# A change to a kernel

A Trainium2 kernel in Tile for eight cores. Each change is traced through the code before it is run; then its result is given, and at the end why.

## The inputs

From the reference program:

~~~python
kernel_name = 'mk_adj_ffn_d1_adj_256_b664ec'
~~~

The reference program's inputs, by name, type and shape, before any split over the cores:

~~~text
x: bfloat16 [3327, 256]
adj: bfloat16 [3327, 3327]
L0_gnn_W: bfloat16 [256, 256]
L0_gnn_We: bfloat16 [8, 1]
L0_gnn_be: bfloat16 [8]
L0_gnn_a_src: bfloat16 [8, 32]
L0_gnn_a_dst: bfloat16 [8, 32]
L0_gnn_Wr: bfloat16 [256, 256]
L0_gnn_br: bfloat16 [256]
L0_ffn_ln1_w: bfloat16 [256]
L0_ffn_ln2_w: bfloat16 [256]
L0_ffn_wq: bfloat16 [256, 256]
L0_ffn_wk: bfloat16 [128, 256]
L0_ffn_wv: bfloat16 [128, 256]
L0_ffn_wo: bfloat16 [256, 256]
L0_ffn_router_w: bfloat16 [8, 256]
L0_ffn_w1: bfloat16 [8, 682, 256]
L0_ffn_w2: bfloat16 [8, 256, 682]
L0_ffn_w3: bfloat16 [8, 682, 256]
~~~

## The kernel

This version passes the check below. Parts that the changes do not touch are left out, as marked.

~~~python
import ml_dtypes
import numpy as np
from concourse import mybir, bass
import concourse.tile as tile
F32, F16, BF16 = mybir.dt.float32, mybir.dt.float16, mybir.dt.bfloat16
U16, U32 = mybir.dt.uint16, mybir.dt.uint32
ALU = mybir.AluOpType
ACT = mybir.ActivationFunctionType
AX = mybir.AxisListType
N, NPAD, M, P, T, C = 3327, 3328, 416, 104, 4, 256
KS = 6
K1 = KS + 1
# ... lines 13 to 15 left out
CAP = 160
GROUPS = [list(range(8))]
# ... lines 18 to 22 left out
def _rope_const():
# ... lines 24 to 26 left out
    for c in range(8):
# ... lines 28 to 30 left out
        for hf in range(2):
            out[c, hf * 64:hf * 64 + 32, 0] = cs
            out[c, hf * 64 + 32:hf * 64 + 64, 0] = cs
            out[c, hf * 64:hf * 64 + 32, 1] = -sn
            out[c, hf * 64 + 32:hf * 64 + 64, 1] = sn
# ... lines 36 to 44 left out
def kernel(tc, ins, outs):
# ... lines 46 to 50 left out
    V, S, G, PE, SY = nc.vector, nc.scalar, nc.gpsimd, nc.tensor, nc.sync
# ... lines 52 to 67 left out
    from contextlib import ExitStack
    with ExitStack() as st:
# ... lines 70 to 73 left out
        xt = ct("xt", [P, T, C], BF16)
        xv = x[0:3320, :].rearrange("(m r) c -> r m c", r=8)
        SY.dma_start(out=xt[:, 0:3, :], in_=xv[bass.ds(pid, 1), 0:312, :].rearrange("o (t p) c -> (o p) t c", p=P))
        SY.dma_start(out=xt[0:103, 3, :], in_=xv[bass.ds(pid, 1), 312:415, :].rearrange("o p c -> (o p) c"))
        SY.dma_start(out=xt[103:104, 3, :], in_=x[bass.ds(lastr, 1), :])
        wn = ct("n_L0_gnn_W", [128, 2, C], BF16)
        S.dma_start(out=wn[:], in_=ins["L0_gnn_W"][:, :].rearrange("(a p) c -> p a c", p=128))
        cp = ct("cp", [128, 128 + 128 + 2 * NV + 16 + CAP], F32)
        S.dma_start(out=cp[:], in_=cpack_d[:, :])
# ... lines 83 to 87 left out
        S.dma_start(out=asd[:, 0, :], in_=ins["L0_gnn_a_dst"][:, :].flatten().rearrange("(a p) -> p a", p=128))
        S.dma_start(out=asd[:, 1, :], in_=ins["L0_gnn_a_src"][:, :].flatten().rearrange("(a p) -> p a", p=128))
        iot = ct("iot", [P, CAP], F16)
        G.tensor_copy(iot[:], cp[0:P, 272 + 2 * NV:])
        idh = ct("idh", [128, 128], F16)
# ... lines 93 to 95 left out
        idb = ct("idb", [128, 128], BF16)
        V.tensor_copy(idb[:], ident)
# ... lines 98 to 106 left out
        ones_r = ct("ones_r", [1, 128], BF16)
        V.memset(ones_r[:], 1.0)
# ... lines 109 to 123 left out
        xbase = nc.dram_tensor("xbase", [P, T * C], F32)
        x1 = ct("x1", [P, T, C], F32)
        y = ct("y", [P, T, C], F32)
        x2 = ct("x2", [P, T, C], F32)
        fl16 = ct("fl16", [P, T, C], F16)
        msk = ct("msk", [P, T, 8], BF16)
        wts = ct("wts", [P, T, 8], F32)
        hhL = ct("hhL", [128, 2, M], F16)
        hhT = ct("hhT", [128, 2, M], F16)
        wqT = ct("wqT", [128, 2, 4, 2, 64], BF16)
        wqR = ct("wqR", [128, 2, 4, 2, 64], BF16)
        wkT = ct("wkT", [128, 2, 2, 2, 64], BF16)
        wkR = ct("wkR", [128, 2, 2, 2, 64], BF16)
        wvT = ct("wvT", [128, 2, 128], BF16)
        woT = ct("woT", [128, 2, 256], BF16)
        rwT = ct("rwT", [128, 2, 8], F32)
        vaug = ct("vaug", [128, NKT, 2, 192], F16)
        kall = ct("kall", [128, 2, NKT, 8, 16], F16)
        ko = ct("ko", [128, 2, M], F16)
# ... lines 143 to 145 left out
        def rsqrt_act(dst, src, eps, tmp):
            S.activation(tmp, src, ACT.Ln, bias=eps)
            S.activation(dst, tmp, ACT.Exp, scale=-0.5)
        def route(t, yT, pl_, pp_):
            ps = pp_.tile([P, 256], F32, name="pao", tag="pao")
            for g in range(2):
                PE.matmul(ps[:], lhsT=yT[:, g, t * P:(t + 1) * P], rhs=woT[:, g, :], start=(g == 0), stop=(g == 1))
# ... lines 153 to 162 left out
            S.copy(fl16[:, t, :], fl[:])
# ... lines 164 to 170 left out
            for ck in range(2):
                PE.matmul(pl[:], lhsT=flf[:, ck, :], rhs=rwT[:, ck, :], start=(ck == 0), stop=(ck == 1))
# ... lines 173 to 180 left out
            S.activation(ex[:], lg[:], ACT.Exp, bias=sm[:, 0:1], accum_out=sm[:, 1:2])
# ... lines 182 to 186 left out
        def store(fall):
            SY.dma_start(out=out[0:2496, :].rearrange("(t p r) c -> p t (r c)", t=3, p=P), in_=fall[:, 0:3, :, :].rearrange("p t r c -> p t (r c)"))
            S.dma_start(out=out[2496:2496 + 824, :].rearrange("(p r) c -> p (r c)", r=8), in_=fall[0:103, 3, :, :].rearrange("p r c -> p (r c)"))
            S.dma_start(out=out[3320:3327, :].rearrange("(o r) c -> o r c", o=1), in_=fall[103:104, 3, 0:7, :])
        with ExitStack() as sa:
            pa = sa.enter_context(tc.tile_pool(name="pa", bufs=1))
            pk = sa.enter_context(tc.tile_pool(name="pk", bufs=2))
            pp = sa.enter_context(tc.tile_pool(name="ppA", bufs=1, space=bass.MemoryType.PSUM))
            adv = adj[0:3320, :].rearrange("(m r) c -> r m c", r=8)
            adt = [pa.tile([P, NPAD], BF16, name="adt%d" % t, tag="adt", bufs=3) for t in range(T)]
            for t in range(T):
                V.memset(adt[t][:, N:NPAD], 0.0)
            def load_adj(t):
                if t < 3:
                    SY.dma_start(out=adt[t][:, 0:N], in_=adv[bass.ds(pid, 1), t * P:(t + 1) * P, :].rearrange("o p c -> (o p) c"))
                else:
                    SY.dma_start(out=adt[t][0:103, 0:N], in_=adv[bass.ds(pid, 1), 312:415, :].rearrange("o p c -> (o p) c"))
                    SY.dma_start(out=adt[t][103:104, 0:N], in_=adj[bass.ds(lastr, 1), :])
            dmask = pa.tile([P, 8 * P], BF16, name="dmask")
            SY.dma_start(out=dmask[:], in_=dmask_d[bass.ds(pid, 1), :, :].rearrange("o p j -> (o p) j"))
            load_adj(0)
            dgb = pa.tile([P, T], BF16, name="dgb")
            dfl = adj[:, :].flatten()[0:3320 * (N + 1)].rearrange("(m r s) -> r m s", r=8, s=N + 1)
            for t in range(3):
                SY.dma_start(out=dgb[:, t:t + 1], in_=dfl[bass.ds(pid, 1), t * P:(t + 1) * P, 0:1].rearrange("o p s -> (o p) s"))
            SY.dma_start(out=dgb[0:103, 3:4], in_=dfl[bass.ds(pid, 1), 312:415, 0:1].rearrange("o p s -> (o p) s"))
            SY.dma_start(out=dgb[103:104, 3:4], in_=adj[bass.ds(lastr, 1), bass.ds(lastr, 1)])
            beb = ct("beb", [P, 8], BF16)
            SY.dma_start(out=beb[:], in_=ins["L0_gnn_be"][:].unsqueeze(0).to_broadcast([P, 8]))
            load_adj(1)
            web = ct("web", [128, 8], BF16)
            SY.dma_start(out=web[:], in_=ins["L0_gnn_We"][:, :].rearrange("h o -> o h").to_broadcast([128, 8]))
            load_adj(2)
            load_adj(3)
            def load_w(name, rows):
                t = ct("n_" + name, [128, rows // 128, C], BF16)
                SY.dma_start(out=t[:], in_=ins[name][:, :].rearrange("(a p) c -> p a c", p=128))
                return t
            wrn = load_w("L0_gnn_Wr", 256)
            brn = ct("brn", [1, 256], BF16)
            SY.dma_start(out=brn[:], in_=ins["L0_gnn_br"][:].unsqueeze(0))
            lnw = ct("lnw", [128, 2, 2], BF16)
            SY.dma_start(out=lnw[:, 0, :], in_=ins["L0_ffn_ln1_w"][:].rearrange("(a p) -> p a", p=128))
            SY.dma_start(out=lnw[:, 1, :], in_=ins["L0_ffn_ln2_w"][:].rearrange("(a p) -> p a", p=128))
            lnwf = ct("lnwf", [128, 2, 2], F32)
            G.tensor_copy(lnwf[:], lnw[:])
            wqn = load_w("L0_ffn_wq", 256)
            wkn = load_w("L0_ffn_wk", 128)
            wvn = load_w("L0_ffn_wv", 128)
            won = load_w("L0_ffn_wo", 256)
            rwn = ct("rwn", [8, C], BF16)
            SY.dma_start(out=rwn[:], in_=ins["L0_ffn_router_w"][:, :])
            wexp = []
            for wi, nm in ((0, "L0_ffn_w1"), (1, "L0_ffn_w3")):
                w = pwx.tile([128, 6, C], BF16, name="wn%d" % wi)
                SY.dma_start(out=w[:, 0:5, :], in_=ins[nm][0, 0:640, :].rearrange("(a p) c -> p a c", p=128))
                SY.dma_start(out=w[0:42, 5, :], in_=ins[nm][0, 640:682, :])
                wexp.append(w)
            w2 = pwx.tile([128, 2, HID], BF16, name="w2n")
            SY.dma_start(out=w2[:], in_=ins["L0_ffn_w2"][0, :, :].rearrange("(a p) f -> p a f", p=128))
            rope = ct("rope", [128, 2, M], F32)
            SY.dma_start(out=rope[:], in_=rope_d[bass.ds(pid, 1), :, :, :].rearrange("o p a m -> (o p) a m"))
            maskb = ct("maskb", [128, 16], BF16)
            SY.dma_start(out=maskb[:], in_=mask_d[bass.ds(pid, 1), :, :].rearrange("o p a -> (o p) a"))
            lal = ct("lal", [1, M], F32)
            SY.dma_start(out=lal[:], in_=lal_d[bass.ds(pid, 1), :])
            keys = [pa.tile([P, NPAD], U32, name="key%d" % i) for i in range(2)]
            for i in range(2):
                kv16 = keys[i][:].bitcast(U16).rearrange("p (j two) -> p j two", two=2)
                G.iota(kv16[:, :, 0].rearrange("p (m r) -> p m r", r=8), pattern=[[1, M], [M, 8]], base=0, channel_multiplier=0,
                       allow_small_or_imprecise_dtypes=True)
            def transpose_to(dst_fn, src, nchunk, rows=128):
                for a in range(nchunk):
                    for ck in range(2):
# ... lines 261 to 266 stand in the diff
                def f(ps, ck, a):
                    S.copy(dst[:, ck, :].rearrange("p (d h) -> p h d", h=8)[:, a * 4:(a + 1) * 4, :],
                           ps[:].rearrange("p (h d) -> p h d", d=32))
                return f
            def plain_dst(dst):
                def f(ps, ck, a):
                    S.copy(dst[:, ck, a * 128:(a + 1) * 128], ps[:])
                return f
            def dup_transpose(dst, rot, src, nch):
                nh = 2 * nch
                for ck in range(2):
                    ps = pp.tile([128, 2, 128], BF16, name="pdup", tag="ptr", bufs=2)
                    for a in range(nch):
                        PE.transpose(ps[:, a, :], src[:, a, ck * 128:(ck + 1) * 128], idb[:])
                    flat = ps[:, 0:nch, :].rearrange("p a f -> p (a f)")
# ... lines 282 to 291 stand in the diff
                        V.tensor_scalar(ablk[:, a, k * 8:(k + 1) * 8], hsel[:, a, :], asd[:, k, a:a + 1], None, ALU.mult)
                wsd = pa.tile([128, 2, 16], F16, name="wsd")
                for ck in range(2):
                    ps = pp.tile([128, 16], F32, name="pwsd", tag="ptr", bufs=2)
                    for a in range(2):
                        PE.matmul(ps[:], lhsT=wn[:, a, ck * 128:(ck + 1) * 128], rhs=ablk[:, a, :], start=(a == 0), stop=(a == 1))
                    V.tensor_copy(wsd[:, ck, :], ps[:])
                xnT = pa.tile([128, 2, 2, M], F16, name="xnT")
                htab = nc.dram_tensor("htab", [NPAD, 272], U16)
                hrow = pa.tile([P, T, 272], U16, name="hrow")
                pay = pa.tile([P, T, 3, 21], F32, name="pay")
                G.memset(pay[:, :, 1:3, 12:13], 0.0)
                Gts = [pa.tile([128, 2, K1, 272], U16, name="Gt%d" % i) for i in range(2)]
                for i in range(2):
                    G.memset(Gts[i][96:128, :, KS, :], 0)
                mv = pa.tile([P, T, 2], F32, name="mv")
                rs = pa.tile([P, T], F32, name="rs")
                for t in range(T):
                    bs = pk.tile([P, 6], F32, name="bs")
                    V.bn_stats(bs[:], xt[:, t, :])
                    V.bn_aggr(mv[:, t, :], bs[:])
                lt = pa.tile([P, T], F32, name="lt")
                rsqrt_act(rs[:], mv[:, :, 1], eps5[0:P, :], lt[:])
                for t in range(T):
                    xn = pk.tile([P, C], F32, name="xn")
                    V.tensor_scalar(xn[:], xt[:, t, :], mv[:, t, 0:1], rs[:, t:t + 1], ALU.subtract, ALU.mult)
                    ps = pp.tile([128, 2, P], F32, name="pxn", tag="pxn" if t % 2 == 0 else "pst")
# ... lines 319 to 321 left out
                    S.copy(hi, ps[:])
                    V.tensor_tensor(xnT[:, 1, :, t * P:(t + 1) * P], ps[:], hi, ALU.subtract)
                def xn_matmul(ps, rhs, t, start, stop):
                    for i, (hl, ck) in enumerate(((0, 0), (0, 1), (1, 0), (1, 1))):
                        PE.matmul(ps, lhsT=xnT[:, hl, ck, t * P:(t + 1) * P], rhs=rhs[:, ck, :], start=start and i == 0, stop=stop and i == 3)
                for t in range(T):
                    ph = pp.tile([P, 272], F32, name="ph", tag="ph" if t % 2 == 0 else "pn")
                    xn_matmul(ph[:, 0:256], WT, t, True, True)
                    xn_matmul(ph[:, 256:272], wsd, t, True, True)
                    S.copy(hrow[:, t, 0:256].bitcast(F16), ph[:, 0:256])
                    S.copy(hrow[:, t, 256:272].bitcast(F32), ph[:, 256:264])
                    V.tensor_tensor(pay[:, t, :, 13:21], ph[:, 264:272].unsqueeze(1).to_broadcast([P, 3, 8]),
                                    beb[0:P, :].unsqueeze(1).to_broadcast([P, 3, 8]), ALU.add)
# ... lines 335 to 339 left out
            sel = pa.tile([P, T, 3, 128], F32, name="sel")
            G.memset(sel[:, :, 1:3, 0:P], 0.0)
            G.memset(sel[:, :, 0, P:128], 0.0)
            G.tensor_copy(sel[:, :, 0, 0:P], ident[0:P, 0:P].unsqueeze(1).to_broadcast([P, T, P]))
            selb = pa.tile([P, T, 3, 128], BF16, name="selb")
            G.tensor_copy(selb[:, :, 0, :], sel[:, :, 0, :])
            G.memset(selb[:, :, 1:3, 0:P], 0.0)
            selTb = pa.tile([128, T, 2, P], BF16, name="selTb")
            NSEG = 8
            SEG = NPAD // NSEG
            B3 = [128, K1, 8]
# ... lines 351 to 370 stand in the diff
                    for jj in range(0, 6, 3):
                        ps = pp.tile([128, 3, 128], BF16, name="pwt", tag="pv", bufs=2)
                        tot = 0
                        for j in range(jj, jj + 3):
                            o, n = HCH[j]
                            PE.transpose(ps[:, j - jj, 0:n], w[0:n, j, ck * 128:(ck + 1) * 128], idb[0:n, 0:n])
                            tot += n
                        S.copy(dst[:, ck, jj * 128:jj * 128 + tot], ps[:].rearrange("p a b -> p (a b)")[:, 0:tot])
            def weights_c(pp):
                dst = wpk[:, 4 * HID:].rearrange("p (j c) -> p j c", c=C)
                for j in range(6):
                    o, n = HCH[j]
                    ps = pp.tile([128, 256], BF16, name="pw2", tag="pv", bufs=2)
# ... lines 384 to 390 stand in the diff
            ovk = pa.tile([P, T, 2], F32, name="ovk")
            G.tensor_copy(pay[:, :, 0, 12], dgb[:])
            sfin = pa.tile([P, 3, T], F32, name="sfin")
            mvs = pa.tile([P, T, 2], F32, name="mvs")
            def scan(t):
                key = keys[t % 2]
                win = adt[t][:, 8 * P * t:8 * P * (t + 1)]
                if t >= 2:
                    G.tensor_tensor(win, win, dmask[:], ALU.mult)
                else:
                    V.tensor_tensor(win, win, dmask[:], ALU.mult)
                kf = key[:].bitcast(F32)
                for q in range(4):
                    lo, hi = 2 * q * SEG, 2 * (q + 1) * SEG
                    S.copy(key[:, lo:hi].bitcast(BF16).rearrange("p (j two) -> p j two", two=2)[:, :, 1], adt[t][:, lo:hi])
                for sg in range(NSEG):
                    V.max(candk[:, t, sg * 8:(sg + 1) * 8], kf[:, sg * SEG:(sg + 1) * SEG])
                    yield
            def pick(t):
                cand, top = candk[:, t, :], topk[:, t, :, :]
                cand2 = pk.tile([P, NSEG * 8], F32, name="cand2")
                V.max(top[:, 0, :], cand)
                yield
                V.match_replace(cand2[:], top[:, 0, :], cand, -1e30)
                yield
                V.max(top[:, 1, :], cand2[:])
                yield
                ov = ovk[:, t, :]
                hi = top.rearrange("p a b -> p (a b)").bitcast(BF16)
                ovb = pk.tile([P, 2], BF16, name="ovb")
                V.tensor_scalar(ovb[:], hi[:, 2 * KS + 1:4 * KS + 2:2 * KS], 0.0, None, ALU.is_gt)
                ppos = pp.tile([P, 1], F32, name="ppos", tag="psm", bufs=2)
# ... lines 423 to 425 left out
                yield
                V.tensor_copy(ov, ovb[:])
                V.max(top[:, 2, :], cand2[:])
                yield
                tf = top.rearrange("p a b -> p (a b)")[:, 0:3 * KS]
                V.tensor_copy(pay[:, t, :, 0:KS], tf.bitcast(U16).rearrange("p (s k two) -> p s k two", two=2, k=KS)[:, :, :, 0])
                V.tensor_scalar(pay[:, t, :, KS:2 * KS], tf.bitcast(BF16).rearrange("p (s k two) -> p s k two", two=2, k=KS)[:, :, :, 1],
# ... lines 433 to 435 left out
                pv = pp.tile([128, 21], F32, name="pv", tag="psm", bufs=2)
                for i in range(3):
                    PE.matmul(pv[:], lhsT=sel[:, t, i, :], rhs=pay[:, t, i, :], start=(i == 0), stop=(i == 2))
                S.copy(selb[:, t, 1:3, P:128], sel[:, t, 1:3, P:128])
                yield
                V.tensor_scalar(nov[:, t, :], ov, -1.0, 1e30, ALU.add, ALU.mult)
                yield
                yield
                idx = pk.tile([128, KS], U32, name="idx", bufs=T)
                V.tensor_copy(idx[:], pv[:, 0:KS])
                vv = pk.tile([128, K1 + 8], F32, name="vv", bufs=T)
                S.copy(vv[:], pv[:, KS:21])
                vvs[t] = vv
                S.copy(posk[:, t:t + 1], ppos[:])
                for k in range(KS):
                    G.indirect_dma_start(out=Gts[t // 2][:, t % 2, k, :], out_offset=None, in_=htab[:, :],
                                         in_offset=bass.IndirectOffsetOnAxis(ap=idx[:, k:k + 1], axis=0))
                pst = pp.tile([128, 3, P], F32, name="pst", tag="pst")
                for i in range(3):
                    PE.matmul(pst[:, 0, :], lhsT=selb[:, t, i, :], rhs=idb[0:P, 0:P], start=(i == 0), stop=(i == 2))
                for i in range(2):
                    PE.matmul(pst[:, 1 + i, :], lhsT=selb[:, t, 1 + i, :], rhs=idb[0:P, 0:P], start=True, stop=True)
                S.copy(selTb[:, t, :, :], pst[:, 1:3, :])
                S.copy(selT[:, t, :], pst[:, 0, :])
                yield
            def logits(t):
                vv = vvs[t]
                bias = pk.tile([128, K1], F32, name="bias")
                V.tensor_scalar(bias[:], vv[:, 0:K1], 0.0, -1e30, ALU.is_le, ALU.mult)
                z = zb[:, t, :, :]
                V.tensor_tensor(z, vv[:, 0:K1].unsqueeze(2).to_broadcast(B3), web[:].unsqueeze(1).to_broadcast(B3), ALU.mult)
                yield
                V.tensor_tensor(z, z, vv[:, K1:K1 + 8].unsqueeze(1).to_broadcast(B3), ALU.add)
# ... lines 469 to 481 stand in the diff
                z2 = pk.tile(B3, F32, name="z2")
                zf = z2[:].rearrange("p k h -> p (k h)")
                V.tensor_tensor(z2[:], zb[:, t, :, :], Gt[:, :, 256:272].bitcast(F32), ALU.add)
                yield
                V.scalar_tensor_tensor(zf, zf, 0.2, zf, ALU.mult, ALU.max)
                yield
                zm = pk.tile([128, 8], BF16, name="zm")
                V.tensor_reduce(zm[:], z2[:].rearrange("p k h -> p h k"), AX.X, ALU.max)
                pmr = pp.tile([P, 2, 8], F32, name="pmr", tag="psm", bufs=2)
                for i in range(2):
                    PE.matmul(pmr[:, i, :], lhsT=selTb[:, t, i, :], rhs=zm[:], start=True, stop=True)
                yield
                yield
                mt = pk.tile([P, 8], BF16, name="mt")
                V.scalar_tensor_tensor(mt[:], pmr[:, 0, :], nov[:, t, 0:1], zm[0:P, :], ALU.add, ALU.max)
                yield
                V.scalar_tensor_tensor(mt[:], pmr[:, 1, :], nov[:, t, 1:2], mt[:], ALU.add, ALU.max)
                pmt = pp.tile([128, 8], F32, name="pmt", tag="psm", bufs=2)
                for i in range(3):
                    PE.matmul(pmt[:], lhsT=selb[:, t, i, :], rhs=mt[:], start=(i == 0), stop=(i == 2))
# ... lines 502 to 520 stand in the diff
                pn = Gws[t]
                rdn = pk.tile([P, 8], F32, name="rdn")
                V.reciprocal(rdn[:], pn[:, 256:264])
                yield
                xg = pk.tile([P, 256], F32, name="xg")
                V.tensor_tensor(xg[:].rearrange("p (d h) -> p d h", h=8), pn[:, 0:256].rearrange("p (d h) -> p d h", h=8),
                                rdn[:].unsqueeze(1).to_broadcast([P, 32, 8]), ALU.mult)
                yield
                x1v = x1[:, t, :].rearrange("p (h d) -> p d h", h=8)
                V.tensor_tensor(x1v, xg[:].rearrange("p (d h) -> p d h", h=8), x1v, ALU.add)
                yield
                bs = pk.tile([P, 6], F32, name="bs2")
                V.bn_stats(bs[:], x1[:, t, :])
                yield
                V.bn_aggr(mvs[:, t, :], bs[:])
                sc = pk.tile([P, 2], F32, name="sc")
                S.activation(sc[:, 1:2], mvs[:, t, 1:2], ACT.Ln, scale=1.0 + 1e-6, bias=eps11[0:P, :])
                S.activation(sc[:, 0:1], sc[:, 1:2], ACT.Exp, scale=-0.5)
                yield
# ... lines 540 to 546 stand in the diff
                    S.activation(hhT[:, ck, t * P:(t + 1) * P], ps[:, ck, :], ACT.Copy, scale=lnwf[:, 0, ck:ck + 1])
                yield
                yield
                for ck in range(2):
# ... lines 551 to 584 stand in the diff
            G.memset(vaug[:].bitcast(U32), 0x3C003C00)
            S.activation(sfin[:, 1, :], mvs[:, :, 1], ACT.Ln, bias=eps5[0:P, :])
            S.activation(sfin[:, 0, :], sfin[:, 1, :], ACT.Exp, scale=-0.5)
            V.scalar_tensor_tensor(sfin[:, 2, :], mvs[:, :, 0], -1.0, sfin[:, 0, :], ALU.mult, ALU.mult)
            for t in range(T):
                S.activation(y[:, t, :], x1[:, t, :], ACT.Identity, bias=sfin[:, 2, t:t + 1], scale=sfin[:, 0, t:t + 1])
            for t in range(T):
                V.tensor_reduce(flg[0:P, t:t + 1], candk[:, t, :].bitcast(BF16).rearrange("p (s k two) -> p s k two", k=8, two=2)[:, :, 7, 1], AX.X, ALU.max)
                V.tensor_copy(flg[0:P, 4 + t:5 + t], topk[:, t, :, :].rearrange("p a b -> p (a b)").bitcast(BF16)[:, 6 * KS + 1:6 * KS + 2])
                V.tensor_copy(ssk[:, t, :], pay[:, t, 0, 13:21])
            V.tensor_reduce(flg[0:P, 8:12], ovk[:], AX.X, ALU.add)
            V.tensor_tensor(flg[0:P, 8:12], flg[0:P, 8:12], posk[:], ALU.add)
        sw = st.enter_context(ExitStack())
        wall = sw.enter_context(tc.tile_pool(name="pwall", bufs=1)).tile([128, 8, WPK], BF16, name="wall")
        with ExitStack() as sb:
# ... lines 600 to 602 left out
            qa = pb.tile([128, 4, M], F16, name="qa")
            vo = pq.tile([16, NKT, 128], F16, name="vo", bufs=1)
            kraw = pq.tile([128, 8, 2, M], F16, name="kraw", bufs=1)
            vall = pq.tile([128, NKT, 128], F16, name="vall", bufs=1)
            with tc.tile_pool(name="ppB1", bufs=2, space=bass.MemoryType.PSUM) as pp1:
# ... lines 608 to 621 left out
                for g in range(2):
                    proj(wkT, wkR, g, ko[:, g, :], False)
                G.memset(ko[64:65, :, :], -1.0)
                for k0 in range(0, NKT, 4):
                    kn = min(4, NKT - k0)
                    pv = pp1.tile([16, 4, 128], F32, name="pv", tag="pv")
                    for kk in range(kn):
                        for ck in range(2):
                            PE.matmul(pv[:, kk, :], lhsT=hhT[:, ck, (k0 + kk) * 16:(k0 + kk + 1) * 16], rhs=wvT[:, ck, :],
                                      start=(ck == 0), stop=(ck == 1))
                    S.copy(vo[:, k0:k0 + kn, :], pv[:, 0:kn, :])
# ... lines 633 to 644 left out
                for h in range(4):
                    proj(wqT, wqR, h, qa[:, h, :], True)
# ... lines 647 to 656 left out
                for g in range(2):
# ... lines 658 to 663 left out
                    V.scalar_tensor_tensor(lv, lv, 0.5, lal[:].unsqueeze(1).to_broadcast([1, 2, M]), ALU.mult, ALU.add)
                    S.activation(qa[64:65, 2 * g:2 * g + 2, :], lv, ACT.Exp, bias=kr[:, g:g + 1])
            engs = (V.tensor_copy, S.copy, V.tensor_copy, S.copy, V.tensor_copy, G.tensor_copy, V.tensor_copy, S.copy)
# ... lines 667 to 672 left out
            yT = pb.tile([128, 2, M], F16, name="yT")
            with tc.tile_pool(name="ppB2", bufs=3, space=bass.MemoryType.PSUM) as pp2, \
                    tc.tile_pool(name="ppB3", bufs=1, space=bass.MemoryType.PSUM) as pp3:
                def scores(kt, g, dst):
                    n = M - 16 * kt
                    for hh_ in range(2):
# ... lines 679 to 681 left out
                        PE.matmul(d[:, 0:16], lhsT=idb[:], rhs=maskb[:], start=False, stop=True)
                lds = []
                for g in range(2):
                    po = pp3.tile([128, 2, 512], F32, name="po", tag="po")
                    for a in range(NKT // 2):
# ... lines 687 to 689 left out
                        ps = pp2.tile([128, 2, 512], F32, name="ps", tag="ps")
# ... lines 691 to 693 left out
                        S.activation(pt[:], ps[:, :, 0:W2], ACT.Exp, scale=0.125)
# ... lines 695 to 703 left out
                    S.activation(rd[:], ld[:], ACT.Exp, scale=-1.0)
# ... lines 705 to 710 left out
            with tc.tile_pool(name="ppB4", bufs=2, space=bass.MemoryType.PSUM) as pp4:
                for t in range(T):
                    route(t, yT, pw, pp4)
        with ExitStack() as sc_:
            pe_ = sc_.enter_context(tc.tile_pool(name="pe", bufs=1))
            ph_ = sc_.enter_context(tc.tile_pool(name="phx", bufs=2))
            ppc = sc_.enter_context(tc.tile_pool(name="ppC", bufs=1, space=bass.MemoryType.PSUM))
            acc = pe_.tile([P, T, C], F32, name="acc")
            G.tensor_tensor(acc[:], x1[:], x2[:], ALU.add)
# ... lines 720 to 723 left out
            posm = pe_.tile([P, T, 8], F16, name="posm")
# ... lines 725 to 736 left out
            wt16 = pe_.tile([P, T, 8], F16, name="wt16")
            G.tensor_copy(wt16[:], wts[:])
            Sel = pe_.tile([P, 8, T, CAP], F16, name="Sel")
            Selw = pe_.tile([P, 8, T, 128], F16, name="Selw")
            Selx = pe_.tile([P, 2, T, 4, CAP - 128], F16, name="Selx")
            for e in range(8):
                V.tensor_tensor(Sel[:, e, :, :], posm[:, :, e:e + 1].to_broadcast([P, T, CAP]), iot[:].unsqueeze(1).to_broadcast([P, T, CAP]), ALU.is_equal)
                wv = wt16[:, :, e:e + 1]
                G.tensor_tensor(Selw[:, e, :, :], Sel[:, e, :, 0:128], wv.to_broadcast([P, T, 128]), ALU.mult)
                G.tensor_tensor(Selx[:, e // 4, :, e % 4, :], Sel[:, e, :, 128:CAP], wv.to_broadcast([P, T, CAP - 128]), ALU.mult)
# ... lines 747 to 749 left out
            def dispatch(e):
                px = ppc.tile([128, 2, CAP], F32, name="px", tag="px")
                for ck in range(2):
                    for t in range(T):
                        PE.matmul(px[:, ck, :], lhsT=fl16[:, t, ck * 128:(ck + 1) * 128], rhs=Sel[:, e, t, :], start=(t == 0), stop=(t == T - 1))
                xe = ph_.tile([128, 2, CAP], F16, name="xe")
                S.activation(xe[:, 0, :], px[:, 0, :], ACT.Copy, scale=lnwf[:, 1, 0:1])
                V.tensor_scalar(xe[:, 1, :], px[:, 1, :], lnwf[:, 1, 1:2], None, ALU.mult)
                return xe
            def combine(sw, ys, last):
                pc = ppc.tile([128, T, P], F16, name="pc", tag="px")
                for t in range(T):
                    PE.transpose(pc[:, t, :], sw(t), idh[0:P, 0:P])
                cw = ph_.tile([128, T, P], F16, name="cw")
                S.copy(cw[:], pc[:])
# ... lines 765 to 768 left out
            for e in range(8):
# ... lines 770 to 784 left out
                py = ppc.tile([128, 2, C], F32, name="py", tag="py")
# ... lines 786 to 792 left out
                S.copy(ys2[e // 4][32 * k:32 * k + 32, :], py[0:CAP - 128, 1, :])
# ... lines 794 to 798 left out
            pfl = ppc.tile([1, 2, 8], F32, name="pflag", tag="px")
# ... lines 800 to 813 left out
        with tc.If(bad > 0), ExitStack() as sf:
            with tc.tile_pool(name="pf", bufs=1) as pf, tc.tile_pool(name="ppf", bufs=1, space=bass.MemoryType.PSUM) as ppf:
# ... lines 816 to 832 left out
                def load_chunk(i, n, table):
                    V.memset(adjc[:], 0.0)
                    for t in range(3):
                        SY.dma_start(out=adjc[:, t, 0:n], in_=adv2[bass.ds(pid, 1), t * P:(t + 1) * P, bass.ds(i * 128, n)].rearrange("o p c -> (o p) c"))
                    SY.dma_start(out=adjc[0:103, 3, 0:n], in_=adv2[bass.ds(pid, 1), 312:415, bass.ds(i * 128, n)].rearrange("o p c -> (o p) c"))
                    SY.dma_start(out=adjc[103:104, 3, 0:n], in_=adj[bass.ds(lastr, 1), bass.ds(i * 128, n)])
                    for r in range(8):
                        SY.dma_start(out=sdb[:, r * 16:(r + 1) * 16, :], in_=hv[r, bass.ds(i * 16, 16), 256:272].unsqueeze(0).to_broadcast([P, 16, 16]))
                        if table:
                            SY.dma_start(out=hc[r * 16:(r + 1) * 16, :], in_=hv[r, bass.ds(i * 16, 16), :])
                    if table:
                        V.tensor_copy(hcf[:], hc[:, 0:256].bitcast(F16))
                def logits(t):
                    V.tensor_copy(ac[:].rearrange("p (r u) -> p r u", r=8), adjc[:, t, :].rearrange("p (u r) -> p r u", r=8))
                    V.tensor_scalar(ab[:], ac[:], 0.0, -1e30, ALU.is_le, ALU.mult)
                    B = [P, 128, 8]
                    V.tensor_tensor(fz[:], ac[:].unsqueeze(2).to_broadcast(B), web[0:P, :].unsqueeze(1).to_broadcast(B), ALU.mult)
                    V.tensor_tensor(fz[:], fz[:], sdb[:].bitcast(F32), ALU.add)
                    V.tensor_tensor(fz[:], fz[:], ssk[:, t, :].unsqueeze(1).to_broadcast(B), ALU.add)
                    zf = fz[:].rearrange("p q h -> p (q h)")
                    V.scalar_tensor_tensor(zf, zf, 0.2, zf, ALU.mult, ALU.max)
                    V.tensor_tensor(fz[:], fz[:], ab[:].unsqueeze(2).to_broadcast(B), ALU.add)
                def chunk_max(i, n):
                    load_chunk(i, n, False)
                    for t in range(T):
                        logits(t)
                        V.tensor_reduce(fr[:], fz[:].rearrange("p q h -> p h q"), AX.X, ALU.max)
                        V.tensor_tensor(fmax[:, t, :], fmax[:, t, :], fr[:], ALU.max)
                def chunk_sum(i, n):
                    load_chunk(i, n, True)
                    for t in range(T):
                        logits(t)
                        V.tensor_tensor(fz[:], fz[:], fmax[:, t, :].unsqueeze(1).to_broadcast([P, 128, 8]), ALU.subtract)
                        S.activation(fz[:], fz[:], ACT.Exp)
# ... lines 867 to 884 left out
                SY.dma_start(out=x1[:].rearrange("p t c -> p (t c)"), in_=xbase[:, :])
                for t in range(T):
                    fa = fagg[:, t, :].rearrange("p (h d) -> p h d", h=8)
                    V.tensor_tensor(fa, fa, fden[:, t, :].unsqueeze(2).to_broadcast([P, 8, 32]), ALU.mult)
                    V.tensor_tensor(x1[:, t, :], x1[:, t, :], fagg[:, t, :], ALU.add)
                    bs = pf.tile([P, 6], F32, name="fbs")
                    V.bn_stats(bs[:], x1[:, t, :])
# ... lines 892 to 895 left out
                    V.tensor_scalar(y[:, t, :], x1[:, t, :], m2[:, 0:1], sc[:, 0:1], ALU.subtract, ALU.mult)
# ... lines 897 to 908 left out
            qa = pg.tile([128, 4, M], F16, name="fqa")
            with tc.tile_pool(name="pf2", bufs=1) as pf, tc.tile_pool(name="ppf2", bufs=1, space=bass.MemoryType.PSUM) as ppf:
                vo = pf.tile([16, NKT, 128], F16, name="fvo")
                kraw = pf.tile([128, 8, 2, M], F16, name="fkraw")
                vall = pf.tile([128, NKT, 128], F16, name="fvall")
# ... lines 914 to 927 left out
                for g in range(2):
                    fproj(wkT, wkR, g, ko[:, g, :], False)
                G.memset(ko[64:65, :, :], -1.0)
                for kt in range(NKT):
                    pv = ppf.tile([16, 128], F32, name="fpv", tag="fpv")
                    for ck in range(2):
                        PE.matmul(pv[:], lhsT=hhT[:, ck, kt * 16:(kt + 1) * 16], rhs=wvT[:, ck, :], start=(ck == 0), stop=(ck == 1))
                    S.copy(vo[:, kt, :], pv[:])
# ... lines 936 to 942 left out
                for h in range(4):
                    fproj(wqT, wqR, h, qa[:, h, :], True)
# ... lines 945 to 948 left out
            yT = pg.tile([128, 2, M], F16, name="fyT")
            with tc.tile_pool(name="pf3", bufs=2) as pf, tc.tile_pool(name="ppf3", bufs=2, space=bass.MemoryType.PSUM) as ppf, \
                    tc.tile_pool(name="ppf4", bufs=1, space=bass.MemoryType.PSUM) as ppg:
                mb = pf.tile([128, 2, M], BF16, name="fmb", bufs=1)
                def fscores(kt, g):
                    ps = ppf.tile([128, 2, 512], F32, name="fs", tag="fs")
                    for hh_ in range(2):
                        d = ps[:, hh_, 0:M - 16 * kt]
                        PE.matmul(d, lhsT=kall[:, g, kt, :, :].rearrange("p r u -> p (r u)"), rhs=qa[:, 2 * g + hh_, 16 * kt:M], start=True, stop=False)
                        PE.matmul(d[:, 0:16], lhsT=idb[:], rhs=maskb[:], start=False, stop=True)
                    return ps, M - 16 * kt
                for g in range(2):
# ... lines 961 to 967 left out
                    for hh_ in range(2):
                        for t in range(T):
                            PE.transpose(pt[:, hh_ * 4 + t, :], mb[:, hh_, t * P:(t + 1) * P], idb[:])
# ... lines 971 to 973 left out
                    V.tensor_tensor(dg[:], idb[0:P, 0:P].unsqueeze(1).to_broadcast([P, 8, P]), mx[:].unsqueeze(2).to_broadcast([P, 8, P]), ALU.mult)
                    pn = ppf.tile([128, 2, 512], F32, name="fpn", tag="fs")
                    for hh_ in range(2):
                        PE.matmul(pn[0:1, hh_, 0:M], lhsT=ones_c[0:P, :], rhs=dg[:, 4 * hh_:4 * hh_ + 4, :], start=True, stop=True)
                    V.tensor_copy(qa[64:65, 2 * g:2 * g + 2, :], pn[0:1, :, 0:M])
                    po = ppg.tile([128, 2, 512], F32, name="fpo", tag="fpo")
                    for kt in range(NKT):
                        ps, n = fscores(kt, g)
                        pt2 = pf.tile([128, 2, M], F16, name="fpt2")
                        S.activation(pt2[:, :, 0:n], ps[:, :, 0:n], ACT.Exp, scale=0.125)
# ... lines 984 to 989 left out
                    S.activation(rd[:], rd[:], ACT.Exp, scale=-1.0)
                    V.tensor_tensor(yT[0:64, g, :], po[0:64, 0, 0:M], rd[0:64, :], ALU.mult)
                    V.tensor_tensor(yT[64:128, g, :], po[64:128, 1, 0:M], rd[64:128, :], ALU.mult)
            with tc.tile_pool(name="pf5", bufs=1) as pf, tc.tile_pool(name="ppf5", bufs=1, space=bass.MemoryType.PSUM) as ppf:
                for t in range(T):
                    route(t, yT, pf, ppf)
        with tc.If(badx > 0):
            with tc.tile_pool(name="pf6", bufs=1) as pf, tc.tile_pool(name="ppf6", bufs=2, space=bass.MemoryType.PSUM) as ppf:
                flT = pf.tile([128, 2, M], F16, name="fflT")
                for t in range(T):
                    for ck in range(2):
                        ps = ppf.tile([128, P], F16, name="fft", tag="fpy")
# ... lines 1002 to 1031 left out
~~~

## The check

Each version is built for the chip and then run in the instruction-level simulator with its race detector on. The run must end, and the outputs must be finite and agree with the reference within bounds. A version can fail by a data race, a semaphore race, a deadlock, NaN or inf, wrong values, a read of memory that it has not written, or a refusal by the build. The simulator fills memory that was never written with NaN and refuses most reads of bytes that still belong to an earlier tile. Tile gives a tile its slot at its first write; tiles of one tag take their slots in the order in which the code first writes them, while other ready work may be reordered; a deadlock over slots is found when the kernel is built.

## Change 1, to the kernel above

~~~diff
--- before.py
+++ after.py
@@ -261,6 +261,7 @@
                         ps = pp.tile([128, 128], BF16, name="ptr", tag="ptr", bufs=2)
                         PE.transpose(ps[:, 0:rows], src[0:rows, a, ck * 128:(ck + 1) * 128], idb[0:rows, 0:rows])
                         dst_fn(ps, ck, a)
+                        yield
             WT = pa.tile([128, 2, 256], BF16, name="WT")
             WrT = pa.tile([128, 2, 256], BF16, name="WrT")
             def perm_dst(dst):
@@ -282,10 +283,11 @@
                     S.copy(dst[:, ck, :, :, :], flat.rearrange("p (h d) -> p h d", h=nh).unsqueeze(2).to_broadcast([128, nh, 2, 64]))
                     pv = flat.rearrange("p (h two d) -> p h two d", two=2, d=32)
                     for hf in range(2):
-                        (S.copy if hf else V.tensor_copy)(
-                            rot[:, ck, :, :, hf * 32:hf * 32 + 32], pv[:, :, 1 - hf, :].unsqueeze(2).to_broadcast([128, nh, 2, 32]))
+                        S.copy(rot[:, ck, :, :, hf * 32:hf * 32 + 32], pv[:, :, 1 - hf, :].unsqueeze(2).to_broadcast([128, nh, 2, 32]))
+                    yield
             with tc.high_priority():
-                transpose_to(perm_dst(WT), wn, 2)
+                for _ in transpose_to(perm_dst(WT), wn, 2):
+                    pass
                 ablk = pa.tile([128, 2, 16], BF16, name="ablk")
                 for a in range(2):
                     for k in range(2):
@@ -351,20 +353,27 @@
             selT = pa.tile([128, T, P], F16, name="selT")
             zb = pa.tile([128, T, K1, 8], F32, name="zb")
             nov = pa.tile([P, T, 2], F32, name="nov")
-            def weights_a():
-                transpose_to(perm_dst(WrT), wrn, 2)
-                dup_transpose(wqT, wqR, wqn, 2)
-                dup_transpose(wkT, wkR, wkn, 1)
-            def weights_b():
-                transpose_to(plain_dst(wvT), wvn, 1)
-                transpose_to(plain_dst(woT), won, 2)
+            def weights():
+                yield from transpose_to(perm_dst(WrT), wrn, 2)
+                brp = pa.tile([1, 256], BF16, name="brp")
+                S.copy(brp[:].rearrange("p (d h) -> p h d", h=8), brn[:].rearrange("p (h d) -> p h d", d=32))
+                for u in range(T):
+                    px = pp.tile([P, 256], F32, name="px", tag="ph")
+                    PE.matmul(px[:], lhsT=idb[0:P, 0:P], rhs=xt[:, u, :].rearrange("p (h d) -> p d h", h=8), start=True, stop=False)
+                    xn_matmul(px[:], WrT, u, False, False)
+                    PE.matmul(px[:], lhsT=ones_r[:, 0:P], rhs=brp[:], start=False, stop=True)
+                    S.copy(x1[:, u, :].rearrange("p (h d) -> p d h", h=8), px[:].rearrange("p (d h) -> p d h", h=8))
+                    yield
+                SY.dma_start(out=xbase[:, :], in_=x1[:].rearrange("p t c -> p (t c)"))
+                yield from dup_transpose(wkT, wkR, wkn, 1)
+                yield from transpose_to(plain_dst(wvT), wvn, 1)
+                yield from dup_transpose(wqT, wqR, wqn, 2)
+                yield from transpose_to(plain_dst(woT), won, 2)
                 for ck in range(2):
                     ps = pp.tile([128, 8], BF16, name="prw", tag="ptr", bufs=2)
                     PE.transpose(ps[:], rwn[:, ck * 128:(ck + 1) * 128], idb[0:8, 0:8])
-                    V.tensor_copy(rwT[:, ck, :], ps[:])
-                brp = pa.tile([1, 256], BF16, name="brp")
-                V.tensor_copy(brp[:].rearrange("p (d h) -> p h d", h=8), brn[:].rearrange("p (h d) -> p h d", d=32))
-                brp_[0] = brp
+                    S.copy(rwT[:, ck, :], ps[:])
+                    yield
             def expert_in(wi, w, pp):
                 dst = wpk[:, wi * 2 * HID:(wi + 1) * 2 * HID].rearrange("p (k f) -> p k f", k=2)
                 for ck in range(2):
@@ -384,7 +393,7 @@
                     for a in range(2):
                         PE.transpose(ps[0:n, a * 128:(a + 1) * 128], w2[:, a, o:o + n], idb[:])
                     S.copy(dst[0:n, j, :], ps[0:n, :])
-            brp_, vvs = [None], {}
+            vvs = {}
             candk = pa.tile([P, T, NSEG * 8], F32, name="candk")
             topk = pa.tile([P, T, 3, 8], F32, name="topk")
             posk = pa.tile([P, T], F32, name="posk")
@@ -469,13 +478,6 @@
                 yield
                 V.tensor_tensor(z, z, bias[:].unsqueeze(2).to_broadcast(B3), ALU.add)
                 yield
-            def residual():
-                for u in range(T):
-                    px = pp.tile([P, 256], F32, name="px", tag="ph")
-                    PE.matmul(px[:], lhsT=idb[0:P, 0:P], rhs=xt[:, u, :].rearrange("p (h d) -> p d h", h=8), start=True, stop=False)
-                    xn_matmul(px[:], WrT, u, False, False)
-                    PE.matmul(px[:], lhsT=ones_r[:, 0:P], rhs=brp_[0][:], start=False, stop=True)
-                    S.copy(x1[:, u, :].rearrange("p (h d) -> p d h", h=8), px[:].rearrange("p (d h) -> p d h", h=8))
             Gws = {}
             def combine_a(t):
                 Gt = Gts[t // 2][:, t % 2, :, :]
@@ -502,19 +504,17 @@
                 yield
                 yield
                 V.tensor_tensor(z2[:], z2[:], pmt[:].unsqueeze(1).to_broadcast(B3), ALU.subtract)
-                ze = pk.tile(B3, F16, name="ze")
-                S.activation(ze[:], z2[:], ACT.Exp)
-                yield
-                yield
-                Gw = pk.tile([128, K1, 256], F16, name="Gw")
-                V.tensor_tensor(Gw[:].rearrange("p k (d h) -> p k d h", h=8),
+                Gw = pk.tile([128, K1, 264], F16, name="Gw")
+                ze = Gw[:, :, 256:264]
+                S.activation(ze, z2[:], ACT.Exp)
+                yield
+                yield
+                V.tensor_tensor(Gw[:, :, 0:256].rearrange("p k (d h) -> p k d h", h=8),
                                 Gt[:, :, 0:256].bitcast(F16).rearrange("p k (d h) -> p k d h", h=8),
-                                ze[:].unsqueeze(2).to_broadcast([128, K1, 32, 8]), ALU.mult)
-                pn = pp.tile([P, 264], F32, name="pn", tag="pn")
+                                ze.unsqueeze(2).to_broadcast([128, K1, 32, 8]), ALU.mult)
+                pn = pp.tile([P, 264], F32, name="pn", tag="pn" if t % 2 == 0 else "ph")
                 for k in range(K1):
-                    PE.matmul(pn[:, 256:264], lhsT=selT[:, t, :], rhs=ze[:, k, :], start=(k == 0), stop=(k == KS))
-                for k in range(K1):
-                    PE.matmul(pn[:, 0:256], lhsT=selT[:, t, :], rhs=Gw[:, k, :], start=(k == 0), stop=(k == KS))
+                    PE.matmul(pn[:], lhsT=selT[:, t, :], rhs=Gw[:, k, :], start=(k == 0), stop=(k == KS))
                 Gws[t] = pn
                 yield
             def combine_b(t):
@@ -540,7 +540,7 @@
                 yield
                 hh = pk.tile([P, C], F32, name="hh")
                 V.tensor_scalar(hh[:], x1[:, t, :], mvs[:, t, 0:1], sc[:, 0:1], ALU.subtract, ALU.mult)
-                ps = pp.tile([128, 2, P], F32, name="phh", tag="pxn")
+                ps = pp.tile([128, 2, P], F32, name="phh", tag="pxn" if t % 2 == 0 else "pst")
                 for ck in range(2):
                     PE.transpose(ps[:, ck, :], hh[:, ck * 128:(ck + 1) * 128], ident[0:P, 0:P])
                 for ck in range(2):
@@ -551,34 +551,33 @@
                     V.scalar_tensor_tensor(hhL[:, ck, t * P:(t + 1) * P], ps[:, ck, :], lnwf[:, 0, ck:ck + 1], hhT[:, ck, t * P:(t + 1) * P],
                                            ALU.mult, ALU.subtract)
                     yield
-            def drain(*gens):
-                gens = list(gens)
+            def drain(*gens, bg=()):
+                gens, bg = list(gens), list(bg)
                 while gens:
-                    for g in list(gens):
+                    for g in gens + bg:
                         try:
                             next(g)
                         except StopIteration:
-                            gens.remove(g)
+                            (gens if g in gens else bg).remove(g)
             def chain(*gens):
                 for g in gens:
                     yield from g
             for i in range(2):
                 S.copy(Gts[i][0:P, :, KS, :], hrow[:, 2 * i:2 * i + 2, :])
-            weights_a()
-            weights_b()
-            residual()
-            SY.dma_start(out=xbase[:, :], in_=x1[:].rearrange("p t c -> p (t c)"))
-            with tc.manual_schedule(engines={mybir.EngineType.DVE}):
+            with tc.manual_schedule(engines={mybir.EngineType.DVE, mybir.EngineType.PE}):
+                wg = weights()
                 with tc.high_priority():
                     drain(scan(0))
                     drain(pick(0), scan(1))
-                    drain(pick(1), scan(2))
-                    drain(pick(2), scan(3))
-                    drain(pick(3), chain(logits(0), logits(1), logits(2), combine_a(0)))
-                drain(chain(logits(3), combine_b(0)), combine_a(1))
-                drain(combine_a(2), combine_b(1))
-                drain(combine_a(3), combine_b(2))
-                drain(combine_b(3))
+                    drain(pick(1), scan(2), bg=[wg])
+                    drain(pick(2), scan(3), bg=[wg])
+                    drain(pick(3), chain(logits(0), combine_a(0)), bg=[wg])
+                    drain(chain(logits(1), combine_a(1)), logits(2), bg=[wg])
+                    drain(combine_a(2), combine_b(0), bg=[wg])
+                drain(wg)
+                drain(logits(3))
+                drain(combine_a(3), combine_b(1))
+                drain(combine_b(2), combine_b(3))
             G.tensor_copy(wpk[0:1, 4 * HID:4 * HID + 1], Gts[1][0:1, 1, KS - 1, 0:1])
             G.memset(wpk[:, 2 * HID * 2:], 0.0)
             G.tensor_copy(vaug[0:1, 0, 0, 0:1], Gts[1][0:1, 1, KS - 1, 0:1])
~~~

### Trace

1. The hunks, in diff order.
 - `transpose_to` and `dup_transpose` become generators, with one yield per (a, ck) and per ck. The `rot` copies go from DVE/ACT to ACT alone. Tag "ptr", two slots.
 - `WT`: its generator is exhausted on the spot by `for _ in ...: pass`.
 - `weights_a`, `weights_b` and `residual` fold into one generator `weights()`. Buffers: WrT, brp, px (tag "ph"), x1, xbase, wkT/R, wvT, wqT/R, woT, rwT.
 - `brp_` goes and `vvs` stays. `residual` is removed.
 - `combine_a`: ze becomes columns 256:264 of Gw [128, 7, 264]. The two pn groups become one. pn takes tag "pn" for even t, "ph" for odd t.
 - `combine_b`: phh takes "pxn" for even t, "pst" for odd t.
 - `drain` gains `bg`. PE joins DVE in `manual_schedule`. The phases are reordered.

2. Is every generator really run to its end? `drain` walks `gens + bg`, a fresh list, so removal during the walk is safe, and an exhausted wg raises StopIteration and is dropped from `bg`. The yields of `weights()` are 4 (WrT) + 4 (px) + 2 (wk) + 2 (wv) + 2 (wq) + 4 (wo) + 2 (rw) = 20. A `scan` has 8 yields, so each drain holding one makes at least 9 rounds. Whatever is left finishes at the latest in `drain(wg)`. The old names `weights_a`, `brp_` and `residual` have no printed user left.

3. Is x1 whole before `combine_b` changes it, and does xbase save the unchanged value? Calls 1 to 4 of wg make WrT, calls 5 to 8 make px for u = 0..3 and copy to x1, and call 9 starts with the `SY.dma_start(out=xbase...)`. All nine fall in `drain(pick(1), scan(2), bg=[wg])`, which has at least 9 rounds. The first `V.tensor_tensor(x1v, ...)` is in combine_b(0), three drains later. Tile sees the DMA's read before that write and orders them. brp is written by `S.copy` at call 5, before its matmul reads it under the same name. wrn, brn and the other weights are loaded above.

4. Tag "ph", one slot: the first writes in order are ph(0), ph(2), px(0..3), pn(1), pn(3). Each px is freed by its ACT copy. pn(1) is written in `drain(chain(logits(1), combine_a(1)), logits(2))`, after every px. pn(3) needs pn(1) free. In `drain(combine_a(3), combine_b(1))` combine_a reaches its pn matmuls in call 10: two yields after z2, two after pmr, one after the first mt, two after pmt, two after ze. combine_b(1) reads pn(1) by `V.reciprocal` in call 1 and by the xg multiply in call 2. Both DVE reads precede on DVE and neither waits for pn(3).

5. Tag "pn": ph(1), ph(3), pn(0), pn(2). In `drain(combine_a(2), combine_b(0))` the same count gives reads of pn(0) in rounds 1 and 2 and the write of pn(2) in round 10. Closed.

6. Tags "pxn" and "pst": phh(0) and phh(2) follow xn 0 and 2. phh(1) and phh(3) follow the pst tiles of pick(0..3), the last in the third bg drain. phh(2) and phh(3) are open together in the last drain, but on different tags. phh(0) and phh(1) were read out in earlier drains, as `drain` returns only when its generators end.

7. Tag "psm", two slots, is the place where the new phase order bites. In `drain(pick(3), chain(logits(0), combine_a(0)), bg=[wg])` logits has 3 yields, so combine_a(0) begins in round 4 and writes pmr in round 6. Formerly three logits took 9 yields first. pick(3) writes ppos in round 4 and, by the printed yields, pv in round 6 just before pmr. So at pmr's first write ppos and pv hold both slots. Can either be freed without pmr?

8. pv is read by `V.tensor_copy(idx[:], ...)` in round 9. On DVE this stands behind mt of round 8, and mt reads pmr. DVE is in manual order, so pv cannot be the one. ppos has the later reader `S.copy(posk[:, t:t + 1], ppos[:])`, also traced in round 9, but on ACT, which is not in `engines={DVE, PE}`. That copy needs the ppos matmuls, which precede pmr on PE. ACT work that is ready may be moved ahead, so it runs, ppos is released, and pmr gets the slot. Lines 423-425 and 433-435 are left out; if they read ppos, they stand at or before round 6 and before zm on DVE.

9. Continuing that drain: mt (rounds 8, 9) reads pmr, and idx (round 9) frees pv together with `S.copy(vv...)`. pmt in round 9 takes a slot freed by pv or by pmr, whose DVE readers all stand before the subtraction that reads pmt. If a left-out yield moved pv to round 7, the order would be ppos, pmr, pv: pv then waits on the same posk copy, and pmt on pmr's release by mt. That closes too. No cycle.

10. Does PE in program order wait for a DMA that waits for PE? The wrn load stands behind load_adj(3), whose tile takes one of three "adt" slots after scan(0) releases adt[0]. scan(0) is DVE and ACT work with no PE input, and wrn's transposes stand after pick(0) on PE. No cycle. In "ptr" each weight transpose is evacuated by ACT alone, so DVE is not drawn in.

11. SBUF slots of pk, two each: bias(1) and bias(2) are open together, bias(0) being done. combine_b(2) and combine_b(3) hold two rdn, xg, hh, bs2 and sc, with those of 0 and 1 released. vv and idx have T slots, so logits(3) may come late.

12. Merged Gw: `S.activation(ze, z2[:], ACT.Exp)` writes [128, 7, 8], and the DVE multiply reads those columns and writes 0:256, disjoint. Each `rhs=Gw[:, k, :]` is [128, 264] F16, and all 264 columns are written. The output is 264 × 4 = 1056 bytes, inside one 2 KiB bank. The Trainium skill's PSUM page says a `first_mm` matmul clears the whole bank's bits on its quadrants; one group with k = 0 starting and k = KS stopping suits that better than two. Numerically the sums are the same. Gw's 3696 bytes replace 3584 + 112, so size is neutral.

13. Are the moved copies legal? The `rot` form on `S.copy` was already used for hf = 1. rwT is fp32 SBUF from PSUM, and brp reads brn in SBUF; the Trainium skill lets ScalarE read PSUM at any dtype. px groups open with start=True and no other group shares their bank meanwhile.

14. PSUM banks: ptr 2, psm 2, ph, pn, pxn, pst make 8, the limit, with no tag added.

15. Weighing: no fault found in the printed lines. The riskiest access is pmr(0)'s first write with ppos(3) and pv(3) open; `S.copy(posk[:, t:t + 1], ppos[:])` on the free ACT order closes it. A small risk remains in how the builder treats PE in manual order. The forecast is that the version passes.

Verdict before the run: it passes the check (chance of passing: 84 in 100).

### Result

The version passed the check.

## Why change 1 passed

A near version deadlocked:

~~~text
concourse.bass_interp.DeadlockException: Deadlock detected!
Tile phh_979 (needed by I-980, InstMatmult from kernel.py::545) is waiting for a slot of tag 'pxn' of pool 'ppA' (bufs=1); all of that tag's slots are held by phh_972.
If the tiles on a line above must be live at the same time, raise bufs= for their tag or give some of them another tag.
Core 0, ins I-981, InstMatmult from kernel.py::545 deadlocked waiting for instruction I-980, InstMatmult from kernel.py::545 to start in instruction I-981
Core 0, ins I-982, InstActivation from kernel.py::547 deadlocked waiting for instruction I-980, InstMatmult from kernel.py::545 to complete in instruction I-982
[cut]
~~~

From that version to this one:

~~~diff
--- before.py
+++ after.py
@@ -541,5 +541,5 @@
                 hh = pk.tile([P, C], F32, name="hh")
                 V.tensor_scalar(hh[:], x1[:, t, :], mvs[:, t, 0:1], sc[:, 0:1], ALU.subtract, ALU.mult)
-                ps = pp.tile([128, 2, P], F32, name="phh", tag="pxn")
+                ps = pp.tile([128, 2, P], F32, name="phh", tag="pxn" if t % 2 == 0 else "pst")
                 for ck in range(2):
                     PE.transpose(ps[:, ck, :], hh[:, ck * 128:(ck + 1) * 128], ident[0:P, 0:P])
~~~

The weakest place is `drain(combine_b(2), combine_b(3))`, which runs two `combine_b` generators in lockstep. The code gives these calls: call 7 writes phh by its transposes, call 9 issues the `hhL` instruction for ck = 0 and call 10 the one for ck = 1. Inside `manual_schedule` DVE keeps the traced order, so `hhL` of t = 3, ck = 0 stands before `hhL` of t = 2, ck = 1.

With one tag of one slot, phh(3) could be written only after phh(2) was released. That release needs the t = 2, ck = 1 reader, which stands behind a DVE reader of phh(3): a cycle. `tag="pxn" if t % 2 == 0 else "pst"` gives phh(3) another slot, and the earlier users of "pst" are done by then.

The near version differs only in that tag. Its message names `phh_979` waiting for `pxn` held by `phh_972`, both phh tiles. That they are t = 3 and t = 2 is likely, since this is the only drain with two `combine_b`; the message does not print t. In the kernel before the change phh always used "pxn", but no drain held two `combine_b`, so the first tile was released before the next was needed.

The deciding rule, that a tile waits for its tag's slot, comes from the message; the order comes from the code.

On a chip. No chip run of this version is shown, and a pass in the simulator leaves that open.

The trace in hindsight. The forecast was right. Step 6 decided it: "phh(2) and phh(3) are open together in the last drain, but on different tags". It did not follow the DVE order that makes one tag fatal, and step 15 ranked the pmr write as riskiest instead.

Step 3 is false in "three drains later": from the `scan(2)` drain to the one holding `combine_b(0)` there are four. Its ordering stands.

The pass settles the slot doubts of steps 7 to 9 for the build. Those steps leaned on left-out lines 423-425 and 433-435, and on ACT moving the posk copy ahead, which no message shows.

To carry over. When a change runs two generators in lockstep under a manual engine order, check for each one-slot tag whether the first tile's last reader is queued behind a reader of the second tile.
